# A change to a kernel

A Trainium2 kernel in raw Bass. Each change is traced through the code before it is run; then its result is given, and at the end why.

## The inputs

From the reference program:

~~~python
kernel_name = 'mk_vit_tower_d4_tok_img256_r4_57e772'
~~~

The reference program's inputs, by name, type and shape:

~~~text
x: float32 [128, 64, 64, 3]
L0_tok_input_grid: float32 [64, 64, 2]
L0_tok_P_w: float32 [5, 32]
L0_tok_P_b: float32 [32]
L0_tok_spec_wr: float32 [4, 32, 32, 16, 16]
L0_tok_spec_wi: float32 [4, 32, 32, 16, 16]
L0_tok_conv_w: float32 [4, 32, 32, 3, 3]
L0_tok_conv_b: float32 [4, 32]
L0_tok_Q1_w: float32 [32, 32]
L0_tok_Q1_b: float32 [32]
L0_tok_Q2_w: float32 [32, 1]
L0_tok_Q2_b: float32 [1]
L0_attn_Wq: float32 [64, 64]
L0_attn_bq: float32 [64]
L0_attn_Wk: float32 [64, 64]
L0_attn_bk: float32 [64]
L0_attn_Wv: float32 [64, 64]
L0_attn_bv: float32 [64]
L0_attn_Wl: float32 [64, 64]
L0_attn_bl: float32 [64]
L0_attn_gamma: float32 [64]
L0_attn_beta: float32 [64]
L0_ffn_ln1_w: float32 [64]
L0_ffn_ln2_w: float32 [64]
L0_ffn_wq: float32 [64, 64]
L0_ffn_wk: float32 [32, 64]
L0_ffn_wv: float32 [32, 64]
L0_ffn_wo: float32 [64, 64]
L0_ffn_router_w: float32 [8, 64]
L0_ffn_w1: float32 [8, 170, 64]
L0_ffn_w2: float32 [8, 64, 170]
L0_ffn_w3: float32 [8, 170, 64]
L1_attn_ln1_g: float32 [64]
L1_attn_ln1_b: float32 [64]
L1_attn_qkv_w: float32 [64, 192]
L1_attn_qkv_b: float32 [192]
L1_attn_bias_table: float32 [1023]
L1_attn_scale: float32 []
L1_attn_proj_w: float32 [64, 64]
L1_attn_proj_b: float32 [64]
L1_attn_ln2_g: float32 [64]
L1_attn_ln2_b: float32 [64]
L1_ffn_W1: float32 [64, 256]
L1_ffn_b1: float32 [256]
L1_ffn_Wg: float32 [256, 8]
L1_ffn_bg: float32 [8]
L1_ffn_Wd: float32 [8, 256, 64]
L1_ffn_bd: float32 [8, 64]
L2_attn_ln1_g: float32 [64]
L2_attn_ln1_b: float32 [64]
L2_attn_Wx: float32 [64, 256]
L2_attn_bx: float32 [256]
L2_attn_Wq: float32 [32, 4]
L2_attn_Wk: float32 [32, 4]
L2_attn_Wv: float32 [32, 32]
L2_attn_Wo: float32 [256, 64]
L2_attn_bo: float32 [64]
L2_attn_ln2_g: float32 [64]
L2_attn_ln2_b: float32 [64]
L2_attn_W1: float32 [64, 256]
L2_attn_b1: float32 [256]
L2_attn_W2: float32 [256, 64]
L2_attn_b2: float32 [64]
L2_ffn_sW1: float32 [64, 64]
L2_ffn_sb1: float32 [64]
L2_ffn_sW2: float32 [64, 128]
L2_ffn_sb2: float32 [128]
L2_ffn_sW3: float32 [128, 64]
L2_ffn_sb3: float32 [64]
L2_ffn_eW1: float32 [4, 64, 128]
L2_ffn_eb1: float32 [4, 128]
L2_ffn_eW2: float32 [4, 128, 64]
L2_ffn_eb2: float32 [4, 64]
L2_ffn_eW3: float32 [4, 64, 64]
L2_ffn_eb3: float32 [4, 64]
L2_ffn_gW: float32 [64, 4]
L2_ffn_gb: float32 [4]
L3_attn_Wq: float32 [64, 512]
L3_attn_Wk: float32 [64, 512]
L3_attn_Wv: float32 [64, 512]
L3_attn_Wo: float32 [512, 64]
L3_ffn_Wg: float32 [64, 8]
L3_ffn_bg: float32 [8]
L3_ffn_W1: float32 [8, 64, 128]
L3_ffn_b1: float32 [8, 128]
L3_ffn_W2: float32 [8, 128, 64]
L3_ffn_b2: float32 [8, 64]
~~~

## The kernel

This version passes the check below. Parts that the changes do not touch are left out, as marked.

~~~python
import numpy as np
import concourse.bass as bass
from concourse import mybir
from contextlib import ExitStack
F32 = mybir.dt.float32
ACT = mybir.ActivationFunctionType
ALU = mybir.AluOpType
AX = mybir.AxisListType
IMGS, ROWS, COLS, WID, LAYERS = 128, 64, 64, 32, 4
MX, MY = 16, 16
J = ROWS // 2
PIX = J * COLS
MODES = 2 * MX * MY
CH = 512
PAIRS = IMGS // 2
XT = IMGS * 6 // 128
ET = 2 + XT
# ... lines 18 to 22 left out
def tokenizer_constants():
# ... lines 24 to 28 left out
    for k, (px, py) in enumerate(cls):
# ... lines 30 to 34 left out
        c = np.where(ky == 0, 1.0, 2.0)[:, None, None, None] / (ROWS * COLS)
        row = 2 * np.arange(16)[None, :] + s[:, None]
        ang = 2 * np.pi * (kx[:, None, None, None, None] * row[:, :, None] / ROWS
                           + ky[:, None, None, None] * w / COLS)
        inv[:, :, 0, k], inv[:, :, 1, k] = c * np.cos(ang), -c * np.sin(ang)
    sign = np.where(np.arange(128) // 32 % 2 == 0, 1.0, -1.0).reshape(128, 1)
    return (np.ascontiguousarray(fwd.reshape(128, 4, 4, 2, 128), np.float32),
            np.ascontiguousarray(inv.reshape(128, 4, 2, CH), np.float32),
            np.ascontiguousarray(sign, np.float32), np.eye(128, dtype=np.float32))
def build_tokenizer(nc, x_pairs, grid_rows, embed_w, embed_b, spec_uv, conv_w, conv_b, q1_w, q1_b, q2_w, q2_b,
                    fwd_dram, inv_dram, sign_dram, eye_dram, tok, h_dram, g_dram, m_dram):
    with ExitStack() as ctx:
        sb = lambda n, s: ctx.enter_context(nc.sbuf_tensor(n, s, F32))
        pb = lambda n, k: ctx.enter_context(nc.psum_tensor(n, [128, k, CH], F32))
# ... lines 49 to 55 stand in the diff
        rows_out = [rows_flat_out[:, PIX * u:PIX * u + PIX] for u in range(2)]
        mixed = [rows_flat_out[:, at:at + 2048] for at in (4096, 6144, 0, 2048)]
        x_modes = rows_flat_out[:, 0:8192].rearrange("p (n m) -> p n m", m=MX * MY)
        x_rows = [ap.rearrange("p (a n) -> p a n", a=2) for ap in (rows_flat[:, 0:4160], rows_flat_out[:, 4096:8256])]
        work = sb("work", [128, 4096])
        inverse = work[:, 0:2048].rearrange("p (y g h x) -> p y g h x", y=2, g=4, h=2)
        spectral = work[:, 2048:4096]
        plane_of = [spectra[:, 2304 * t:2304 * t + 2304] if t < 7 else work[:, 0:2304] for t in range(ET)]
        planes = [ap[:, 0:PLANE] for ap in plane_of]
        inner = [ap[:, PITCH + 1:PITCH + 1 + J * PITCH].rearrange("p (j w) -> p j w", w=PITCH)[:, :, 0:COLS]
                 for ap in plane_of]
        by_row = sb("by_row", [128, 2, 1024])
        folded = sb("folded", [128, 2, 2, 4, 128])
        turned_both = sb("turned", [128, 2, 2, 4, 128])
        inv_copy = [sb(f"inv_copy{a}", [128, 2, CH]) for a in range(2)]
        turned = [turned_both[:, q, :, :, :] for q in range(2)]
        modes_out = [rows_flat[:, MODES * t:MODES * t + MODES] for t in range(ET)]
        tok_out = [spectra[:, CH * u:CH * u + CH] for u in range(2)]
        mode_tile = [sb(f"mode_tile{u}", [128, 4, 2, WID]) for u in range(2)]
        fwd = sb("fwd_basis", [128, 4, 4, 2, 128])
        inv = sb("inv_basis", [128, 4, 2, CH])
        eye = sb("eye", [128, 128])
        sign = sb("sign", [128, 1])
        expand_bd = sb("expand_bd", [128, 64])
        embed_t = sb("embed_t", [128, 90])
        x_conv = sb("x_conv", [128, 32])
        conv_bd = sb("conv_bd", [128, 3, 32])
        conv_t = sb("conv_taps", [128, 3, 3, WID])
        conv_bias = sb("conv_bias", [128, 1])
        q1_t = sb("q1_taps", [128, 32])
        q1_bias = sb("q1_bias", [128, 1])
        q1_bias01 = sb("q1_bias01", [128, 1])
        q2_bd = sb("q2_bd", [128, 4])
        q2_bias = sb("q2_bias", [128, 1])
        uv_flat = [sb("uv", [128, 2048])[:], by_row[:].rearrange("p x n -> p (x n)"),
                   folded[:].rearrange("p y x b n -> p (y x b n)"), turned_both[:].rearrange("p q x b n -> p (q x b n)")]
        uv = [ap.rearrange("p (x r y o) -> p x r y o", x=2, r=2, y=MY) for ap in uv_flat]
        zb, ab, tb = pb("zbank", 4), pb("abank", 2), pb("tbank", 2)
        gb = zb[:, 3, :]
        mix_bank = [[zb[:, y, :] for y in range(4)], [ab[:, 0, :], ab[:, 1, :], tb[:, 0, :], tb[:, 1, :]]]
        mix_half = [[zb[:, 0:2, :], zb[:, 2:4, :]], [ab[:, 0:2, :], tb[:, 0:2, :]]]
        xbank = [[zb[:, g, :] for g in range(4)], [ab[:, 0, :], ab[:, 1, :], tb[:, 0, :], tb[:, 1, :]]]
        scratch = lambda name, shape: nc.dram_tensor(name, shape, F32, kind="Internal").ap()
        x_pad = scratch("x_pad", (IMGS, 2, 3, PLANE))
        grid_pad = scratch("grid_pad", (2, 3, PLANE))
        grid_slots = scratch("grid_slots", (4, 3, RUN))
        x_spec = scratch("x_spec", (IMGS, 6, 2, MX * MY))
        grid_spec = scratch("grid_spec", (6, 2, MX * MY))
        m_img = scratch("m_img", (IMGS, 4, 8, CH))
# ... lines 105 to 113 left out
        tile_in = [sem(f"tile_loaded{t}") for t in range(ET)]
# ... lines 115 to 122 left out
        x_conv_done = sem("x_conv_done")
        x_conv_ready = sem("x_conv_ready")
        rows_loaded = [sem(f"rows_loaded{u}") for u in range(2)]
        modes_loaded = [sem(f"modes_loaded{u}") for u in range(2)]
        z_done = sem("z_done")
        z_free = sem("z_added")
        spec_ready = sem("spectral_ready")
        a_done = sem("inverse_done")
        a_copied = sem("inverse_copied")
        l1_done = sem("inverse_summed")
        h_new = sem("h_new")
        flip_done = sem("flip_done")
        turned_copied = sem("turned_copied")
        rows_folded = sem("rows_folded")
# ... lines 137 to 142 stand in the diff
        q1_scaled = sem("q1_scaled")
        q1_leaky = sem("q1_leaky")
        q2_done = sem("q2_done")
        tok_ready = sem("tok_ready")
        tok_stored = [sem(f"tok_stored{u}") for u in range(2)]
        uv_in = [sem(f"uv_loaded{v}") for v in range(4)]
        uv_ready = sem("uv_signed")
        uv_cleared = sem("uv_cleared")
        mix_done = sem("mix_done")
        mixed_act = sem("mixed_copied_act")
        mixed_dve = sem("mixed_copied_dve")
        m_stored = [sem(f"m_stored{v}") for v in range(4)]
        NP = PAIRS // 2
        NZERO = ET + 2 + 7
        LAST = LAYERS - 1
        def need(eng, signal, value):
            if not (isinstance(value, int) and value <= 0):
                eng.wait_ge(signal, value)
        def pe_need(pe, signal, value):
            if not (isinstance(value, int) and value <= 0):
                pe.wait_ge(signal, value)
                pe.nop(nofuse=True)
# ... lines 165 to 167 left out
        def looped(eng, start, end):
            return nc.Fori(start, end, engines=bass.OrderedEngineSet([eng.engine]))
        def over_layer(eng, body):
            body(0)
            with looped(eng, 1, NP - 1) as i:
                body(i)
            body(NP - 1)
        def over_head(eng, body):
            body(0)
            body(1)
            with looped(eng, 2, NP - 1) as i:
                body(i)
            body(NP - 1)
        is_first = lambda n: isinstance(n, int) and n == 0
        is_last = lambda n: isinstance(n, int) and n == PAIRS - 1
        tile_s = lambda t: t if t < 2 else (t - 2) // 3
        x_tiles = x_pairs.rearrange("n (a p) x -> p (n a) x", a=2)
        def sp_embed_loads(sp):
# ... lines 186 to 190 left out
            for t in range(2, ET):
# ... lines 192 to 202 left out
        def sp_store_spectrum(sp, t):
            sp.wait_ge(g_ready, t + 1)
# ... lines 205 to 215 left out
        def sp_expansion(sp):
            for ri in range(2):
                for s in range(2):
                    cols = slice(32 * ri, 32 * ri + 32)
# ... lines 220 to 226 left out
        def sp_late_constants(sp, r):
            column = lambda ap: ap.rearrange("(c o) -> c o", o=1)
            part, at = slice(32 * r, 32 * r + 32), 36 + 3 * r
# ... lines 230 to 251 left out
        def sp_grid_modes(sp):
            sp.wait_ge(g_stored, 16 * 2)
            for g in range(4):
                at = 32 * g + 12
                sp.dma_start(x_modes[at:at + 12, :, :],
                             grid_spec.rearrange("p r m -> (p r) m").unsqueeze(1).broadcast_to([12, 32, MX * MY]))\
                    .then_inc(x_modes_in, 16)
        def sp_embed_stores(sp):
            for t in range(ET):
# ... lines 261 to 263 left out
            sp.wait_ge(pad_stored, 16 * ET)
            sp.wait_ge(g_stored, 16 * ET)
# ... lines 266 to 275 left out
        def sp_x_rows(sp, u, n):
            for dx in range(3):
                for s in range(2):
# ... lines 279 to 281 left out
                    sp.dma_start(x_rows[u][alone:alone + 3, :, 0:SPAN],
                                 x_pad[bass.ds(2 * n, 2), 1 - s, :, start:start + SPAN].rearrange("a c x -> c a x"))\
                        .then_inc(x_rows_in[u], 16)
                    sp.dma_start(x_rows[u][both:both + 6, :, 0:SPAN],
                                 x_pad[bass.ds(2 * n, 2), :, :, PITCH + dx:PITCH + dx + SPAN].rearrange("a r c x -> (r c) a x"))\
                        .then_inc(x_rows_in[u], 16)
        def sp_h_rows(sp, u, n):
            for h in range(2):
                at = COLS + PIX // 2 * h
                sp.dma_start(rows_in[u][:, at:at + PIX // 2].rearrange("c (p x) -> c p x", p=4),
                             h_in[bass.ds(n, 1), h, :, :, :].rearrange("n c p x -> (n c) p x")).then_inc(rows_loaded[u], 16)
        def sp_conv_weights(sp, l):
            layer = lambda dy: conv_w[bass.ds(l, 1), dy, :, :, :].rearrange("l c x o -> (l c) x o")
            for a in range(2):
                for s in range(2):
                    at = 32 * (2 * a + s)
                    for so in range(2):
                        sp.dma_start(conv_t[at:at + 32, :, so, :], layer(s - so + 1)).then_inc(conv_in, 16)
                    sp.dma_start(conv_t[at:at + 32, :, 2, :], layer(0 if s else 2)).then_inc(conv_in, 16)
            for k in range(4):
                sp.dma_start(conv_bias[32 * k:32 * k + 32, :],
                             conv_b[bass.ds(l, 1), :].rearrange("l (c o) -> (l c) o", o=1)).then_inc(conv_in, 16)
        NCONV = 16
        def sp_store_rows(sp, u, n, layers):
            sp.wait_ge(h_new, 2 * (layers + n) + 2)
            sp.wait_ge(zeroed, NZERO)
            for p in range(4):
                sp.dma_start(h_sec[bass.ds(n, 1), p, :, :, :].rearrange("n c g x -> (n c) g x"),
                             rows_out[u][32 * p:32 * p + 32, :].rearrange("c (g x) -> c g x", g=4))\
                    .then_inc(h_stored[u], 16)
        def sp_store_tokens(sp, u, n):
            sp.wait_ge(tok_ready, n + 1)
            sp.wait_ge(zeroed, NZERO)
            for k in range(4):
                for h in range(2):
                    sp.dma_start(tok[bass.ds(2 * n + k // 2, 1), k % 2, 16 * h:16 * h + 16, :].rearrange("g (p j) w -> (g p) j w", p=4),
                                 tok_out[u][k:k + 97:32, 256 * h:256 * h + 256].rearrange("p (j w) -> p j w", w=COLS))\
                        .then_inc(tok_stored[u], 16)
        def sp_load_modes(sp, u, n):
            for a in range(2):
                sp.dma_start(mode_tile[u][:, :, a, :],
                             m_img[bass.ds(2 * n + a, 1), :, :, :].rearrange("n k b (m o) -> (n b m) k o", o=WID))\
                    .then_inc(modes_loaded[u], 16)
        def sp_load_weights(sp, l, a):
            v = a % 4
            if a >= 4:
                sp.wait_ge(mix_done, 8 * l + a - 3)
                sp.wait_ge(zeroed, NZERO)
            elif a == 0:
                sp_need(sp, mix_done, 8 * l)
            elif a == 1:
                sp.wait_ge(cols_folded, 2 * (ET + PAIRS * l))
                sp.wait_ge(zeroed, NZERO)
            elif a == 2:
                sp.wait_ge(flip_done, 2 * (ET + PAIRS * l))
                sp.wait_ge(zeroed, NZERO)
            else:
                sp.wait_ge(fwd_done, 2 * (ET + PAIRS * l))
                sp.wait_ge(zeroed, NZERO)
            for px in range(2):
                sp.dma_start(uv[v][64 * px:64 * px + 64, px, :, :, :].rearrange("p r y o -> p (r y o)"),
                             spec_uv[bass.ds(l, 1), 8 * px + a, :, :].rearrange("l p n -> (l p) n")).then_inc(uv_in[v], 16)
        def sp_store_mixed(sp, l, a):
            sp.wait_ge(mixed_act, 8 * l + a + 1)
            sp.wait_ge(zeroed, NZERO)
            sp.wait_ge(mixed_dve, 8 * l + a + 1)
# ... lines 348 to 360 stand in the diff
                sp.wait_ge(slots_stored, 16 * 4)
                sp_grid_rows(sp, 0)
                sp_x_rows(sp, 0, 0)
            else:
                for u in range(2):
                    sp_need(sp, h_stored[u], 64 * NP * l)
                sp_need(sp, pads_zeroed, l)
                sp_h_rows(sp, 0, 0)
                sp_h_rows(sp, 1, 1)
            sp_store_mixed(sp, l, 7)
            for v in range(4):
                sp.wait_ge(m_stored[v], 16 * 2 * (l + 1))
                sp.wait_ge(zeroed, NZERO)
            sp_load_modes(sp, 0, 0)
            if kind == "first":
                sp_grid_rows(sp, 1)
                sp_x_rows(sp, 1, 1)
        def sp_layer(sp, l, kind):
            layers = PAIRS * l
            rows = sp_x_rows if kind == "first" else sp_h_rows
            def body(i):
                for u in range(2):
# ... lines 383 to 389 left out
                    if kind == "last":
                        if not (isinstance(n, int) and n < 3):
# ... lines 392 to 395 left out
                    if isinstance(n, int) and n == PAIRS - 2:
                        sp_load_weights(sp, l + 1, 0)
# ... lines 398 to 404 left out
            for a in range(1, 4):
                sp_load_weights(sp, l + 1, a)
# ... lines 407 to 409 left out
        def _(sp):
            sp_embed_loads(sp)
            sp.wait_ge(zeroed, NZERO)
            for t in range(ET):
# ... lines 414 to 416 left out
            sp_load_weights(sp, 0, 0)
# ... lines 418 to 421 left out
            sp_mix(sp, 0, "first")
            sp_layer(sp, 0, "first")
# ... lines 424 to 431 left out
            sp.wait_ge(g_stored, 16 * ET)
            for v in range(4):
                sp.wait_ge(m_stored[v], 16 * 2 * LAYERS)
        @block.gpsimd
        def _(pool):
            for t in range(2):
                nc.gpsimd.memset(planes[t], 0.0).then_inc(zeroed, 1)
                pool.wait_ge(zeroed, 2 * t + 1)
                nc.gpsimd.memset(inner[t], 1.0).then_inc(zeroed, 1)
            for t in range(2, ET):
                nc.gpsimd.memset(planes[t], 0.0).then_inc(zeroed, 1)
            nc.gpsimd.memset(expand_bd[:], 0.0).then_inc(zeroed, 1)
            nc.gpsimd.memset(embed_t[:], 0.0).then_inc(zeroed, 1)
            nc.gpsimd.memset(q2_bd[:], 0.0).then_inc(zeroed, 1)
            nc.gpsimd.memset(conv_bd[:], 0.0).then_inc(zeroed, 1)
# ... lines 447 to 452 stand in the diff
                v = by_row[:].rearrange("p x (j v w) -> p (x j) v w", v=2, w=COLS // 2)
                for y, op in ((0, ALU.add), (1, ALU.subtract)):
# ... lines 455 to 465 stand in the diff
            if a == 0:
                pe.wait_ge(modes_loaded[u], 32 * (i + NP * l + 1))
                pe.nop(nofuse=True)
            pe_need(pe, a_copied, 2 * n + a)
            for s in range(2):
                for k in range(4):
                    for p in range(4):
                        last = nc.tensor.matmul(ab[32 * p:32 * p + 32, s, 128 * k:128 * k + 128], mode_tile[u][:, k, a, :],
                                                inv[:, k, s, 128 * p:128 * p + 128], start=True, stop=True)
            last.then_inc(a_done, 1)
        def pe_x_conv(pe, u, i, l):
            n = 2 * i + u + PAIRS * l
            pe_need(pe, z_free, 2 * n)
            pe.wait_ge(x_rows_in[u], 192 * (i + 1))
            pe.nop(nofuse=True)
            if isinstance(n, int) and n < 2:
                pe_need(pe, grid_rows_in[u], 96)
            for a in range(2):
                if a == 1:
                    pe.wait_ge(g_ready, ET + n - 1)
                    pe.nop(nofuse=True)
                planes_of = x_rows[u][:, a, 0:J * PITCH].rearrange("p (h q j w) -> p q h j w", h=2, q=4, w=PITCH)
                for p in range(4):
                    for s in range(2):
                        part = slice(64 * s, 64 * s + 54)
# ... lines 491 to 493 left out
        def pe_conv(pe, u, i, kind, l, head=()):
            n = 2 * i + u + PAIRS * l
            pe_need(pe, z_free, 2 * n)
            pe.wait_ge(rows_loaded[u], 32 * (i + NP * (l - 1) + 1))
            pe.nop(nofuse=True)
            SHIFTED = ((1, slice(0, COLS), slice(0, COLS)), (0, slice(1, COLS), slice(0, COLS - 1)),
                       (2, slice(0, COLS - 1), slice(1, COLS)))
# ... lines 501 to 503 left out
            for so in range(2):
                if so == 1 and len(head) > 1:
                    pe_q2(pe, head[1])
                if so == 1 and kind != "last":
                    pe.wait_ge(g_ready, ET + n - 1)
                    pe.nop(nofuse=True)
                for dx, out, src in SHIFTED:
                    for p in range(4):
                        for a in range(2):
                            part = slice(64 * a, 64 * a + 64)
# ... lines 514 to 517 left out
            for dx, out, src in SHIFTED:
                for p in range(4):
                    for a in range(2):
                        for s in range(2):
                            part = slice(32 * (2 * a + s), 32 * (2 * a + s) + 32)
# ... lines 523 to 526 left out
        def pe_flip(pe, g, q, tile=False):
            pe.wait_ge(cols_folded, 2 * g + q + 1)
            pe.nop(nofuse=True)
            pe_need(pe, turned_copied, 2 * g + q)
# ... lines 531 to 537 left out
        def pe_forward(pe, n, before, layers, q):
            g = n + before
            pe.wait_ge(turned_copied, 2 * g + q + 1)
            pe.nop(nofuse=True)
            if q == 0:
                pe_need(pe, z_free, 2 * (layers + n) + (2 if is_last(n) else 3))
            for p in range(4):
                for s in range(2):
                    for x in range(2):
                        last = nc.tensor.matmul(by_mode(gb[64 * x:64 * x + 64, 0:256])[:, :, :, q, :],
# ... lines 548 to 551 left out
        def pe_tile_forward(pe, t, q):
            pe.wait_ge(turned_copied, 2 * t + q + 1)
            pe.nop(nofuse=True)
            if q == 0:
                pe_need(pe, g_ready, t - 1)
# ... lines 557 to 562 left out
        def pe_q1(pe, u, m, r):
            if r == 0:
                pe.wait_ge(h_new, 2 * (PAIRS * LAST + m) + 2)
                pe.nop(nofuse=True)
                pe_need(pe, tok_ready, m)
            pe_need(pe, q1_leaky, 2 * m + r)
            for k in range(4):
                for p in range(2):
                    part = slice(32 * (2 * r + p), 32 * (2 * r + p) + 32)
                    last = nc.tensor.matmul(tb[32 * k:32 * k + 32, p, :], q1_t[part, :], rows_out[u][part, CH * k:CH * k + CH],
# ... lines 573 to 575 left out
        def pe_q2(pe, m):
            pe.wait_ge(q1_leaky, 2 * m + 2)
            pe.nop(nofuse=True)
# ... lines 579 to 581 left out
        def pe_pair(pe, u, i, kind, l):
            n = 2 * i + u
            before, layers = ET + PAIRS * l, PAIRS * l
# ... lines 585 to 591 left out
            if kind == "first":
                pe_x_conv(pe, u, i, l)
            elif kind == "last" and late:
                pe_conv(pe, u, i, kind, l, (n - 1,) if isinstance(n, int) and n < 2 else (n - 1, n - 2))
# ... lines 596 to 612 left out
        def pe_last(pe, kind, l):
            before, layers = ET + PAIRS * l, PAIRS * l
# ... lines 615 to 624 left out
        def _(pe):
# ... lines 626 to 631 left out
            def expand(i):
                if i == 0:
                    pe.wait_ge(expand_in, 16 * 15)
                    pe.wait_ge(x_modes_in, 16 * 8)
                    pe.wait_ge(g_ready, ET)
                    pe.wait_ge(turned_copied, 2 * ET)
                elif i >= 2:
                    pe.wait_ge(expand_act, i - 1)
                    pe.wait_ge(expand_dve, i - 1)
                pe.nop(nofuse=True)
                for px in range(2):
                    for g in range(4):
                        rows = slice(32 * g, 32 * g + 24)
                        last = nc.tensor.matmul(xbank[i % 2][g][64 * px:64 * px + 64, :], expand_bd[rows, :],
                                                x_modes[rows, 4 * i:4 * i + 4, 128 * px:128 * px + 128], start=True, stop=True)
                last.then_inc(expanded, 1)
            def mix(l, first):
                if first:
                    for i in range(8):
                        expand(i)
                    pe.wait_ge(expand_act, 8)
                    pe.wait_ge(expand_dve, 8)
# ... lines 654 to 659 stand in the diff
                    pe.wait_ge(uv_ready, 16 * l + 2 * a + 2)
                    pe.nop(nofuse=True)
                    if a in (1, 2, 3):
                        pe.wait_ge(uv_cleared, 6 * l + 2 * a)
                        pe.nop(nofuse=True)
                    pe_need(pe, mixed_act, 8 * l + a - 1)
                    pe_need(pe, mixed_dve, 8 * l + a - 1)
                    for y in range(MY):
                        out = mix_bank[a % 2][y // 4][:, 128 * (y % 4):128 * (y % 4) + 128]
                        last = nc.tensor.matmul(out.rearrange("p (x r o) -> p x r o", x=2, r=2),
                                                g_img[:, :, 16 * a + y], uv[a % 4][:, :, :, y, :], start=True, stop=True)
                    last.then_inc(mix_done, 1)
            def mix_out(l):
                pe.wait_ge(mixed_act, 8 * (l + 1))
                pe.nop(nofuse=True)
                pe.wait_ge(mixed_dve, 8 * (l + 1))
                pe.nop(nofuse=True)
                pe.wait_ge(conv_in, 64 + 16 * NCONV * l)
                pe.nop(nofuse=True)
            pe.wait_ge(basis_in, 32)
            for t in range(ET + 1):
# ... lines 681 to 684 left out
                if t < ET:
# ... lines 686 to 689 left out
            pe.nop(nofuse=True)
# ... lines 691 to 695 left out
            pe_need(pe, x_conv_ready, 1)
            run("first", 0)
# ... lines 698 to 701 left out
            mix(LAST, False)
            mix_out(LAST)
            run("last", LAST)
        @block.scalar
        def _(act):
            def inverse_copy(n, a):
                act.wait_ge(a_done, 2 * n + a + 1)
                need(act, l1_done, 2 * n + a - 1)
                nc.scalar.activation(inv_copy[a][:], ab[:], ACT.Identity).then_inc(a_copied, 1)
            def turned_copy(g, q):
                act.wait_ge(flip_done, 2 * g + q + 1)
                need(act, fwd_done, 2 * g + q - 1)
                nc.scalar.activation(turned[q].rearrange("p x b n -> p x (b n)"), tb[:], ACT.Identity)\
# ... lines 715 to 730 stand in the diff
                nc.scalar.activation(by_row[:, r, :].rearrange("p (b n) -> p b n", b=2), tb[:], ACT.Identity,
                                     bias=q1_bias01[:], scale=0.01).then_inc(q1_scaled, 1)
            def tokens(u, m, i):
                act.wait_ge(q2_done, m + 1)
                need(act, tok_stored[u], 128 * i)
                nc.scalar.activation(tok_out[u], tb[:, 0, :], ACT.Identity, bias=q2_bias[:]).then_inc(tok_ready, 1)
            def pair(u, i, kind, l):
                n, layers = 2 * i + u, PAIRS * l
                late = not is_first(n)
                def next_inverse(a):
                    if not is_last(n):
                        inverse_copy(n + 1 + layers, a)
                if is_first(n):
                    inverse_copy(n + layers, 0)
                    inverse_copy(n + layers, 1)
                if kind == "last":
                    if not (isinstance(n, int) and n < 2):
# ... lines 748 to 755 left out
                g = n - 1 + ET + layers
# ... lines 757 to 764 left out
            def run(kind, l):
                def body(i):
                    for u in range(2):
                        pair(u, i, kind, l)
                (over_head if kind == "last" else over_layer)(act, body)
                if kind != "last":
                    for q in range(2):
                        turned_copy(PAIRS - 1 + ET + PAIRS * l, q)
                    modes_copy(1, PAIRS - 1, l, NP - 1)
                else:
                    tokens(0, PAIRS - 2, NP - 1)
                    scaled(PAIRS - 1, 0)
                    scaled(PAIRS - 1, 1)
                    tokens(1, PAIRS - 1, NP - 1)
            def mix(l, first):
                if first:
# ... lines 781 to 788 stand in the diff
                    need(act, m_stored[a % 4], 16 * (2 * l + a // 4))
                    nc.scalar.activation(mixed_of(a, 0), mix_half[a % 2][0].rearrange("p b (y x n) -> p (b y) x n", y=4, x=2),
                                         ACT.Identity).then_inc(mixed_act, 1)
            def layer(l, kind):
                mix(l, kind == "first")
                if kind == "first":
                    act.wait_ge(x_conv_done, 1)
                    for s in range(2):
                        part = slice(64 * s, 64 * s + 54)
                        last = nc.scalar.activation(x_conv[part, :], ab[part, 0, 0:32], ACT.Identity)
                    last.then_inc(x_conv_ready, 1)
                run(kind, l)
            for t in range(ET):
                for q in range(2):
                    turned_copy(t, q)
                act.wait_ge(fwd_done, 2 * t + 2)
                nc.scalar.activation(modes_out[t], zb[:, 2 + t % 2, :], ACT.Identity).then_inc(g_ready, 1)
            layer(0, "first")
            with act.Fori(1, LAST) as l:
                layer(l, "mid")
            act.wait_ge(q_ready, 1)
            layer(LAST, "last")
        @block.vector
        def _(dve):
# ... lines 813 to 826 left out
            def new_rows(u, n, kind, l, i):
                g = n + PAIRS * l
                need(dve, h_stored[u], 64 * (NP * l + i) if kind != "last" else 64 * NP * LAST)
                if kind != "last":
                    dve.wait_ge(rows_folded, ET + g - 1)
# ... lines 832 to 835 left out
                for k, a in enumerate((1, 0)):
                    half = slice(1024 * a, 1024 * a + 1024)
# ... lines 838 to 847 left out
            def fold_rows(g, up, low, out):
                need(dve, cols_folded, 2 * g)
                nc.vector.tensor_tensor(out[0], up, low, ALU.add)
                nc.vector.tensor_tensor(out[1], up, low, ALU.subtract).then_inc(rows_folded, 1)
            def fold_cols(g):
                dve.wait_ge(rows_folded, g + 1)
                v = by_row[:].rearrange("p x (j v w) -> p (x j) v w", v=2, w=COLS // 2)
                for y, op in ((0, ALU.add), (1, ALU.subtract)):
                    need(dve, flip_done, 2 * g + y - 1)
                    nc.vector.tensor_tensor(folded[:, y, :, :, :].rearrange("p x b (j w) -> p (x b j) w", w=COLS // 2),
                                            v[:, :, 0, :], v[:, :, 1, :], op).then_inc(cols_folded, 1)
            def fold_tile(t):
                dve.wait_ge(tile_in[t], 16)
                dve.wait_ge(zeroed, ET + 2)
                out = [by_row[:, x, :].rearrange("p (j w) -> p j w", w=COLS) for x in range(2)]
                fold_rows(t, inner[t][:, 0:16, :], inner[t][:, 16:32, :], out)
                fold_cols(t)
            def fold_pair(u, n, layers):
# ... lines 866 to 868 left out
                fold_rows(ET + layers + n, halves[:, 0, :, :], halves[:, 1, :, :], out)
# ... lines 870 to 905 left out
                def body(i):
                    for u in range(2):
                        pair(u, i, kind, l)
                (over_head if kind == "last" else over_layer)(dve, body)
                if kind == "last":
                    for r in range(2):
                        head(PAIRS - 1, r)
            def clear(v):
                for x in range(2):
                    nc.vector.memset(uv_flat[v][64 * x:64 * x + 64, 1024 * (1 - x):1024 * (1 - x) + 1024], 0.0)\
                        .then_inc(uv_cleared, 1)
            def mix(l, first):
                if first:
# ... lines 919 to 926 stand in the diff
                    for u in range(2):
                        nc.vector.memset(rows_in[u][:, 0:COLS], 0.0)
                        last = nc.vector.memset(rows_in[u][:, COLS + PIX:PADDED], 0.0)
                    last.then_inc(pads_zeroed, 1)
                for a in range(9):
                    if a < 8:
                        v = a % 4
                        if a == 1:
                            dve.wait_ge(cols_folded, 2 * (ET + PAIRS * l))
                            clear(v)
                        elif a == 2:
                            dve.wait_ge(flip_done, 2 * (ET + PAIRS * l))
                            clear(v)
                        elif a == 3:
                            dve.wait_ge(fwd_done, 2 * (ET + PAIRS * l))
                            clear(v)
                        dve.wait_ge(uv_in[v], 32 * (2 * l + a // 4 + 1))
                        for x in range(2):
                            part = slice(64 * x, 64 * x + 64)
# ... lines 946 to 953 left out
            for t in range(ET):
# ... lines 955 to 960 left out
            run("first", 0)
# ... lines 962 to 970 left out
R = range(U)
# ... lines 972 to 993 left out
    c["before"] = np.tile((e[None, :] < e[:, None]).astype(np.float32).reshape(1, 64), (128, 1))
# ... lines 995 to 1011 left out
def block_weights(i):
# ... lines 1013 to 1109 left out
    w["l2f_g"], w["l2f_gb"] = both(i[a + "gW"]), row(i[a + "gb"])
# ... lines 1111 to 1124 left out
    out, at, where = np.zeros((128, total), np.float32), 0, {}
# ... lines 1126 to 1192 left out
    def sem(self, stage, who):
        return self.sems[stage, who]
    def count(self, stage, who, step, u, it):
        return it * self.period[stage, who] + (self.steps[stage, who].index(step) * U + u + 1)
class Engine:
    def __init__(self, signals, who, eng, stage, it, apart=False):
        self.s, self.who, self.eng, self.stage, self.it, self.apart = signals, who, eng, stage, it, apart
        self.left = len(signals.steps[stage, who]) * U if (stage, who) in signals.steps else 0
    def need(self, who, step, u):
        self.eng.wait_ge(self.s.sem(self.stage, who), self.s.count(self.stage, who, step, u, self.it))
        if self.apart:
            self.eng.nop(nofuse=True)
# ... lines 1205 to 1211 left out
def build_blocks(nc, tok, out_dram, weights_dram, consts_dram, where_w, where_c):
    with ExitStack() as ctx:
        sb = lambda n, s: ctx.enter_context(nc.sbuf_tensor(n, s, F32))
        sem = lambda n: ctx.enter_context(nc.semaphore(n))
        wts = sb("weights", [128, weights_dram.shape[1]])
        cst = sb("constants", [128, consts_dram.shape[1]])
# ... lines 1218 to 1221 left out
        hl = sb("hl", [64, TOKENS])
        hx = sb("hx", [128, TOKENS // 128, 64])
        bn = sb("bn", [64, 24])
        per = lambda n, s: [sb(f"{n}{u}", s) for u in R]
# ... lines 1226 to 1231 left out
        xs = sb("x_stacked", [128, T, U, 64])
        xTs = sb("xT_stacked", [128, BLK])
        gs = sb("gates_stacked", [128, T, 40])
        small = sb("small", [128, U, 224])
        small_b = sb("small_b", [128, U, 224])
        spare = sb("spare", [128, 32])
# ... lines 1238 to 1249 left out
        lo, hi = slice(0, 64), slice(64, 128)
# ... lines 1251 to 1262 left out
        def moments_vector(d, tag, src, first=None):
            for u in R:
                if first:
                    first(u)
# ... lines 1267 to 1271 left out
            for u in R:
                d.need("dve", tag + ".stats", u)
                d.eng.nop(nofuse=True)
# ... lines 1275 to 1286 left out
        def ln_vector(d, tag, src, dst, first=None, out=None):
            moments_vector(d, tag, src, first)
# ... lines 1289 to 1334 left out
        def stacked_scalar(a, tag, scale=None, bias=None):
# ... lines 1336 to 1341 left out
            a.done_both(nc.scalar.activation(xTs[:], B[0][0][:], ACT.Identity, **kw))
# ... lines 1343 to 1353 left out
        at = lambda t: 128 * (2 * (t % 2) + t // 2)
# ... lines 1355 to 1361 left out
        def halves_scalar(a, tag, scale):
            for u in R:
                a.need("pe", tag + ".flip", u)
                a.done(nc.scalar.activation(x2(u), B[u][0][:, 0:256], ACT.Identity, scale=W(scale)), tag + ".xT", u)
# ... lines 1366 to 1389 left out
        def rank_vector(d, score, n, k, before, after, to=None):
# ... lines 1391 to 1448 left out
        def attn_scalar(a, name, scale, weight=1.0):
            a.need("pe", "q", 1)
            a.done_both(nc.scalar.activation(Q[0][:], B[0][1][:], ACT.Identity, bias=W(name + "_bq")))
# ... lines 1452 to 1454 left out
            a.done_both(nc.scalar.activation(a_pT.rearrange("p t n -> p (t n)"), B[1][2][:], ACT.Identity, scale=weight))
            a.need("pe", "attended", 1)
            a.done_both(nc.scalar.activation(a_oT[:].rearrange("p (t n c) -> p n t c", t=T, n=2),
                                             banks[0][:, 1:3, 0:256].rearrange("p n (t c) -> p n t c", t=T), ACT.Identity))
# ... lines 1459 to 1540 left out
        def l0a_scalar(a):
            for g in R:
                a.need("pe", f"flip{g}", 1)
                a.done_both(nc.scalar.activation(g_xT[g], B[g][0][:], ACT.Identity))
            for g in R:
                a.need("pe", f"q{g}", 1)
                a.done_both(nc.scalar.activation(g_q[g], B[g][1][:], ACT.Identity, bias=W("l0a_bq")))
# ... lines 1548 to 1550 left out
            for g in R:
                a.need("pe", f"pT{g}", 1)
                a.done_both(nc.scalar.activation(g_pT[g].rearrange("p t n -> p (t n)"), B[g][2][:], ACT.Identity))
            for g in R:
                a.need("pe", f"attended{g}", 1)
                a.done_both(nc.scalar.activation(g_o[g].rearrange("p (t n c) -> p n t c", t=T, n=2),
                                                 banks[g][:, 0:2, 0:256].rearrange("p n (t c) -> p n t c", t=T),
                                                 ACT.Identity))
# ... lines 1559 to 1563 left out
        def l0a_vector(d):
# ... lines 1565 to 1572 left out
            for g in R:
                for u in R:
                    d.need("dve", f"x.stats{g}", u)
                    d.eng.nop(nofuse=True)
# ... lines 1577 to 1619 left out
            for g in R:
                for u in R:
                    d.done(V.tensor_tensor(hx[:, bass.ds(T * token_block(d.it, g, u), T), :], gh[g][u][:],
                                           g_xs[g][:, :, u, :], ALU.add), f"hx{g}", u)
            for g in R:
                for u in R:
                    d.need("pe", f"hl{g}", u)
                    d.done(V.tensor_scalar(hl[:, bass.ds(BLK * token_block(d.it, g, u), BLK)], B[g][2 + u][lo, :],
# ... lines 1628 to 1642 left out
        def l0b_vector(d):
            for g in R:
                for u in R:
                    d.done(V.tensor_scalar(g_n[g][u][lo, :], hl[:, bass.ds(BLK * token_block(d.it, g, u), BLK)], bn[:, 17:18],
                                           bn[:, 20:21], ALU.add, ALU.mult), f"normed{g}", u)
            for g in R:
                for u in R:
                    home = hx[:, bass.ds(T * token_block(d.it, g, u), T), :]
# ... lines 1651 to 1653 left out
        two = lambda ap: ap.rearrange("p (n c) -> p n c", n=2)
# ... lines 1655 to 1663 left out
        def l0f_tensor(p):
# ... lines 1665 to 1684 left out
            for u in R:
                p.need("act", "v", u)
                p.need("dve", "k", u)
                for b in range(BATCHES):
                    o = slice(64 * (b % 2), 64 * (b % 2) + 64)
                    for g in range(4):
                        rows = slice(32 * g, 32 * g + 32)
# ... lines 1692 to 1707 left out
            for u in R:
                p.need("act", "pT0", u)
                p.need("dve", "pT1", u)
                for b in range(BATCHES):
                    for i in range(2):
                        for odd, part in enumerate((lo, hi)):
                            o = slice(64 * odd + 32 * i, 64 * odd + 32 * i + 32)
# ... lines 1715 to 1740 left out
            for j in range(NTILE + 1):
                if j < NTILE:
                    cols = slice(128 * j, 128 * j + 128)
# ... lines 1744 to 1764 left out
            for u in R:
                p.need("act", "yT", u)
                half = slice(64 * u, 64 * u + 64)
# ... lines 1768 to 1771 left out
        def l0f_scalar(a):
# ... lines 1773 to 1777 left out
            for u in R:
                a.need("pe", "v", u)
                a.done(nc.scalar.activation(two(A16[u][:, 512:1024]), banks[u][:, 0:2, 0:256], ACT.Identity), "v", u)
            exp_scalar(a, f_e, 0.25)
            for u in R:
                a.need("pe", "pT0", u)
                a.done(nc.scalar.activation(pT[u][:, 0:4, :].rearrange("p t n -> p (t n)"), B[u][0][:], ACT.Identity),
                       "pT0", u)
            for u in R:
                a.need("pe", "attended", u)
                a.done(nc.scalar.activation(o4(u)[lo, :], B[u][2][lo, :], ACT.Identity), "oT0", u)
# ... lines 1789 to 1794 left out
            for u in R:
                a.need("pe", "gatesT", u)
                a.done(nc.scalar.activation(gT(u), B[u][3][32 * u:32 * u + 8, :], ACT.Identity), "gatesT", u)
# ... lines 1798 to 1803 left out
            for u in R:
                a.need("pe", f"down{NTILE - 1}", u)
                a.done(nc.scalar.activation(yT(u), B[u][0][64 * u:64 * u + 64, :], ACT.Identity), "yT", u)
        def l0f_vector(d):
            h0 = [hx[:, bass.ds(T * blk(d.it, u), T), :] for u in R]
            def ready0(u):
                d.eng.wait_ge(sig.sem("l0b", "dve"), sig.count("l0b", "dve", "h1", U - 1, ITERS // 2 - 1))
            moments_vector(d, "x", h0, first=ready0)
# ... lines 1812 to 1884 left out
        def small_softmax(d, src, n, after, exp_step, at=96, who="pe", by_half=lambda ap: ap):
            m, s = slice(80, 84), slice(84, 88)
# ... lines 1887 to 1904 left out
        def small_exp(a, n, step, at=96):
# ... lines 1906 to 1924 left out
        def l1a_vector(d):
# ... lines 1926 to 1935 left out
            ln_vector(d, "o", x, r, first=lambda u: d.need("dve", "proj", u))
# ... lines 1937 to 1963 left out
        def expert_scalar(a, k, bank, bias, kept):
            for u in R:
                a.need("pe", f"y{k}", u)
                a.done(nc.scalar.activation(kept(u, k), bank(u)[:], ACT.Identity, bias=W(bias)[:, k:k + 1]), f"ye{k}", u)
# ... lines 1968 to 2016 left out
        def l1f_scalar(a):
# ... lines 2018 to 2026 left out
            a.done_both(nc.scalar.activation(f_lg, B[1][0][lo, :], ACT.Identity, bias=W("l1f_bg")))
# ... lines 2028 to 2031 left out
            a.done_both(nc.scalar.activation(f_yT, B[0][2][:], ACT.Identity))
# ... lines 2033 to 2128 left out
        def l2a_scalar(a):
# ... lines 2130 to 2134 left out
            for u in R:
                a.need("pe", "hid0", u)
                a.done(nc.scalar.activation(H[u][:, 0, :], B[u][1][:], ACT.Identity, bias=W("l2a_bx")[:, 0:1]), "hid0", u)
            a.need("pe", "qk", 1)
            a.done_both(nc.scalar.activation(a2_raw, B[0][3][:], ACT.Identity))
# ... lines 2140 to 2142 left out
            for u in R:
                a.need("pe", "v", u)
                for b in range(2):
                    last = nc.scalar.activation(a2_v(u)[:, 2 * b:2 * b + 2, :], tf(B[u][1 + b][:], 2), ACT.Identity)
                a.done(last, "v", u)
            for u in R:
                a.need("pe", "kT", u)
                a.need("pool", "zeros", u)
                for k in range(2):
                    for part in (lo, hi):
                        last = nc.scalar.activation(spread(u, a2_k4, k, part), of(B[0][3][:], u)[part, k:T:2, 32:64],
                                                    ACT.Identity)
                a.done(last, "k4", u)
            for u in R:
                a.need("pe", "q4T", u)
                a.done(nc.scalar.activation(Q[u][:], B[u][1][:], ACT.Identity), "q4T", u)
            for u in R:
                a.need("pe", "o0", u)
                a.done(nc.scalar.activation(a2_o(u)[:, 0, :], B[u][2][:], ACT.Identity), "o0", u)
# ... lines 2162 to 2171 left out
            a.done_both(nc.scalar.activation(a2_yT, B[0][0][:], ACT.Identity, bias=W("l2a_fb2")))
        def l2a_vector(d):
# ... lines 2174 to 2231 left out
            ln_vector(d, "f", x, r, first=lambda u: d.need("dve", "fx", u), out=x_of)
# ... lines 2233 to 2293 left out
        def l2f_scalar(a):
# ... lines 2295 to 2317 left out
            a.done_both(nc.scalar.activation(e_yT, B[0][0][:], ACT.Identity, bias=W("l2f_sb3")))
# ... lines 2319 to 2366 left out
        def l3a_tensor(p):
# ... lines 2368 to 2373 left out
            def heads_tensor(k):
                cols = slice(128 * k, 128 * k + 128)
# ... lines 2376 to 2430 left out
        def l3a_scalar(a):
# ... lines 2432 to 2435 left out
            for t in (2, 0):
                for u in R:
                    a.need("pe", f"v{t}", u)
                    a.done(nc.scalar.activation(V8(u)[:, t, :], B[u][t][:], ACT.Identity), f"v{t}", u)
            for k in range(4):
                for u in R:
                    a.need("pe", f"q{k}", u)
                    a.done(nc.scalar.activation(Q[u][:], B[u][0][:], ACT.Identity), f"q{k}", u)
# ... lines 2444 to 2527 left out
        def l3f_scalar(a):
# ... lines 2529 to 2540 left out
            a.done_both(nc.scalar.activation(m_yT, B[0][1][:], ACT.Identity))
# ... lines 2542 to 2565 left out
        first = where_w["l0a_beta"][1] + where_w["l0a_beta"][2]
# ... lines 2567 to 2569 left out
        def _(sp):
            sp.dma_start(cst[:], consts_dram).then_inc(loaded, 16)
            sp.dma_start(wts[:, 0:first], weights_dram[:, 0:first]).then_inc(loaded, 16)
# ... lines 2573 to 2577 left out
            sp.dma_start(wts[:, first:], weights_dram[:, first:]).then_inc(rest, 16)
            with sp.Fori(1, ITERS // 2) as it:
                for g in R:
                    for u in R:
                        sp.wait_ge(sig.sem("l0a", "dve"), sig.count("l0a", "dve", f"hx{g}", u, it) - sig.count("l0a", "dve", f"hx{g}", u, 1) + sig.count("l0a", "dve", f"hx{g}", u, 0))
                        sp.wait_ge(ready, 1)
                        sp.dma_start(gh[g][u][:], tiles[bass.ds(token_block(it, g, u), 1)].rearrange("b p t f -> (b p) t f"))\
                            .then_inc(h_in[g][u], 16)
            with sp.Fori(0, ITERS) as it:
                for u in R:
                    sp.wait_ge(sig.sem(STAGES[-1], "dve"), sig.count(STAGES[-1], "dve", "h", u, it))
                    sp.wait_ge(ready, 1)
                    sp.dma_start(outs[bass.ds(blk(it, u), 1)].rearrange("b p t f -> (b p) t f"), h[u][:])\
# ... lines 2591 to 2603 left out
        def _(pe):
# ... lines 2605 to 2610 left out
            with nc.Fori(0, ITERS, engines=bass.OrderedEngineSet([pe.engine]), hint_back_edge=True) as it:
# ... lines 2612 to 2655 left out
def tokenizer_inputs(i):
# ... lines 2657 to 2662 left out
    d["spec_uv"] = np.concatenate([np.concatenate([wr, wi], 2).reshape(LAYERS, MX, 64, CH),
                                   np.concatenate([wi, wr], 2).reshape(LAYERS, MX, 64, CH)], 3)
# ... lines 2665 to 2668 left out
def kernel(**inputs):
# ... lines 2670 to 2678 left out
    out = nc.dram_tensor("out_0_dram", (IMGS, ROWS, COLS), F32, kind="ExternalOutput").ap()
    scratch = lambda name, shape: nc.dram_tensor(name, shape, F32, kind="Internal").ap()
    tokens = scratch("tokens", (IMGS, ROWS, COLS))
    build_tokenizer(nc, a["x_pairs"], a["grid_rows"], a["embed_w"], a["embed_b"], a["spec_uv"], a["conv_w"],
                    a["conv_b"], a["q1_w"], a["q1_b"], a["q2_w"], a["q2_b"], a["fwd"], a["inv"], a["tw"], a["eye"],
                    tokens.rearrange("g (j s) w -> g s j w", s=2),
                    scratch("h_rows", (PAIRS, 2, 2, WID, PIX)), scratch("g_modes", (2, WID, 2, 4, IMGS, MX * MY // 4)),
# ... lines 2686 to 2690 left out
~~~

## The check

Each version is built for the chip and then run in the instruction-level simulator with its race detector on. The run must end, and the outputs must be finite and agree with the reference within bounds. A version can fail by a data race, a semaphore race, a deadlock, NaN or inf, wrong values, a read of memory that it has not written, or a refusal by the build. The simulator fills memory that was never written with NaN and refuses most reads of bytes that still belong to an earlier tile. The race detector takes semaphore waits and drains, with what follows from them, as order. Queue order serves between TensorE's matmuls and transposes, except in the row-tile case below; on another engine it does not order a compute instruction's write after an earlier compute instruction's read, whatever the distance. It also counts as data races, when nothing orders them, two engines on one PSUM bank and 32-partition quadrant, reads included; two matmuls from different row tiles of one tiling mode into one bank and quadrant; and two Pool instructions in which different Q7 cores both read or both write the same 16 partitions, the cores being counted from each operand's start partition. A wait on an engine's compute instruction covers its earlier compute instructions. Most reads of SBUF or PSUM bytes last written under another tensor's name are refused, padding included.

## Change 1, to the kernel above

~~~diff
--- before.py
+++ after.py
@@ -49,7 +49,8 @@
         sem = lambda n: ctx.enter_context(nc.semaphore(n))
         PADDED = PIX + 2 * COLS
         spectra = sb("spectra", [128, IMGS * 128])
-        g_img = spectra[:].rearrange("p (n m) -> p n m", n=IMGS)
+        g_img = spectra[:].rearrange("p (m n) -> p n m", n=IMGS)
+        placed = sb("placed", [128, 2 * MX * MY // 2])
         rows_flat = sb("rows_in", [128, 2 * PADDED])
         rows_in = [rows_flat[:, PADDED * u:PADDED * u + PADDED] for u in range(2)]
         rows_flat_out = sb("rows_out", [128, 2 * PIX + 4160])
@@ -137,6 +138,7 @@
         cols_folded = sem("cols_folded")
         fwd_done = sem("fwd_done")
         g_ready = sem("g_ready")
+        g_placed = sem("g_placed")
         h_stored = [sem(f"h_stored{u}") for u in range(2)]
         g_stored = sem("g_stored")
         q1_done = sem("q1_done")
@@ -348,13 +350,16 @@
             sp.wait_ge(zeroed, NZERO)
             sp.dma_start(m_img[:, :, a, :], mixed[a % 4].rearrange("p (k x) -> p k x", k=4)).then_inc(m_stored[a % 4], 16)
         def sp_mix(sp, l, kind):
+            if kind == "first":
+                for a in range(1, 4):
+                    sp_load_weights(sp, l, a)
             for a in range(8):
-                if a >= 4 or (a >= 1 and kind == "first"):
-                    sp_load_weights(sp, l, a)
                 if kind == "first" and a in (1, 2, 3, 4):
                     sp_slot(sp, a - 1)
                 if a >= 1:
                     sp_store_mixed(sp, l, a - 1)
+                if 1 <= a <= 4:
+                    sp_load_weights(sp, l, a + 3)
                 if kind == "first" and a >= 4:
                     sp_late_constants(sp, a - 4)
             if kind == "first":
@@ -447,6 +452,18 @@
             nc.gpsimd.memset(rows_flat[:, MODES * ET:], 0.0).then_inc(zeroed, 1)
             nc.gpsimd.memset(rows_flat_out[:], 0.0).then_inc(zeroed, 1)
             nc.gpsimd.memset(uv_flat[0], 0.0).then_inc(zeroed, 1)
+            def place(n, l):
+                pool.wait_ge(g_ready, ET + PAIRS * l + n + 1)
+                pool.nop(nofuse=True)
+                for x in range(2):
+                    for a in range(2):
+                        at = 64 * x + 32 * a
+                        for r in range(2):
+                            part = slice(64 * x + 32 * r, 64 * x + 32 * r + 32)
+                            image = g_img[part, 2 * n + a, :] if isinstance(n, int) else \
+                                g_img[part, bass.ds(2 * n + a, 1), :].rearrange("p n m -> p (n m)")
+                            last = nc.gpsimd.tensor_copy(image, placed[at:at + 32, 128 * r:128 * r + 128])
+                last.then_inc(g_placed, 1)
             def fold_cols(g):
                 pool.wait_ge(rows_folded, g + 1)
                 pool.nop(nofuse=True)
@@ -455,11 +472,19 @@
                     need(pool, flip_done, 2 * g + y - 1)
                     nc.gpsimd.tensor_tensor(folded[:, y, :, :, :].rearrange("p x b (j w) -> p (x b j) w", w=COLS // 2),
                                             v[:, :, 0, :], v[:, :, 1, :], op).then_inc(cols_folded, 1)
-            with looped(pool, 0, PAIRS) as n:
-                fold_cols(ET + n)
+            def layer(l):
+                need(pool, g_placed, PAIRS * l)
+                fold_cols(ET + PAIRS * l)
+                with looped(pool, 1, PAIRS) as n:
+                    need(pool, g_placed, PAIRS * l + n - 1)
+                    fold_cols(ET + PAIRS * l + n)
+                    pool.wait_ge(cols_folded, 2 * (ET + PAIRS * l + n) + 2)
+                    place(n - 1, l)
+                pool.wait_ge(cols_folded, 2 * (ET + PAIRS * l + PAIRS))
+                place(PAIRS - 1, l)
+            layer(0)
             with pool.Fori(1, LAST) as l:
-                with looped(pool, 0, PAIRS) as n:
-                    fold_cols(ET + PAIRS * l + n)
+                layer(l)
         section = lambda ap: ap.rearrange("c (h j w) -> c h j w", h=2, w=COLS)
         def pe_inverse(pe, u, i, l, a):
             n = 2 * i + u + PAIRS * l
@@ -654,6 +679,7 @@
                 else:
                     pe_need(pe, z_free, 2 * PAIRS * l)
                     pe_need(pe, g_ready, ET + PAIRS * l)
+                    pe_need(pe, g_placed, PAIRS * l)
                     pe_need(pe, a_copied, 2 * PAIRS * l)
                     pe_need(pe, turned_copied, 2 * (ET + PAIRS * l))
                 for a in range(8):
@@ -715,16 +741,8 @@
                     .then_inc(turned_copied, 1)
             def modes_copy(u, n, l, i):
                 act.wait_ge(fwd_done, 2 * (ET + PAIRS * l + n) + 2)
-                act.nop(nofuse=True)
-                for x in range(2):
-                    for a in range(2):
-                        at = 64 * x + 32 * a
-                        for r in range(2):
-                            part = slice(64 * x + 32 * r, 64 * x + 32 * r + 32)
-                            image = g_img[part, 2 * n + a, :] if isinstance(n, int) else \
-                                g_img[part, bass.ds(2 * n + a, 1), :].rearrange("p n m -> p (n m)")
-                            last = nc.scalar.activation(image, gb[at:at + 32, 128 * r:128 * r + 128], ACT.Identity)
-                last.then_inc(g_ready, 1)
+                need(act, g_placed, PAIRS * l + n)
+                nc.scalar.activation(placed[:], gb[:, 0:256], ACT.Identity).then_inc(g_ready, 1)
             def scaled(m, r):
                 act.wait_ge(q1_done, 2 * m + r + 1)
                 need(act, q1_leaky, 2 * m + r - 1)
@@ -781,8 +799,9 @@
                     for i in range(8):
                         act.wait_ge(expanded, i + 1)
                         for g in range(2):
-                            at = 128 * (32 * g + 4 * i)
-                            last = nc.scalar.activation(spectra[:, at:at + CH], xbank[i % 2][g], ACT.Identity)
+                            at = 32 * g + 4 * i
+                            last = nc.scalar.activation(g_img[:, at:at + 4, :], xbank[i % 2][g].rearrange("p (n m) -> p n m", n=4),
+                                                        ACT.Identity)
                         last.then_inc(expand_act, 1)
                 for a in range(8):
                     act.wait_ge(mix_done, 8 * l + a + 1)
@@ -919,8 +938,8 @@
                     for i in range(8):
                         dve.wait_ge(expanded, i + 1)
                         for g in range(2, 4):
-                            at = 128 * (32 * g + 4 * i)
-                            last = nc.vector.tensor_copy(spectra[:, at:at + CH], xbank[i % 2][g])
+                            at = 32 * g + 4 * i
+                            last = nc.vector.tensor_copy(g_img[:, at:at + 4, :], xbank[i % 2][g].rearrange("p (n m) -> p n m", n=4))
                         last.then_inc(expand_dve, 1)
                 else:
                     need(dve, z_done, PAIRS * l)
~~~

### Trace

1. Hunks in order.
   - `g_img` becomes a mode-major view of `spectra`; `placed` [128, 256] fp32 is new.
   - Semaphore `g_placed` is new.
   - `sp_mix` issues weight loads 1..3 up front in the first layer, and load a+3 after store a-1 for a = 1..4.
   - Pool gains `place(n, l)`: eight 32-partition copies from `placed` into `g_img`.
   - Pool's fold loops become `layer(l)`, with folds and places interleaved.
   - PE `mix` waits on `g_placed` for later layers.
   - ACT `modes_copy` becomes one copy, `gb[:, 0:256]` to `placed`.
   - ACT and DVE expansion copies write through `g_img[:, at:at + 4, :]`.

2. Space. MX*MY = 256, ET = 8 and PADDED = 2176.
   - Large tensors in bytes: spectra 65536, rows_in 17408, rows_out 33024, work 16384, by_row, folded and turned 24576, inv_copy 8192, mode_tile 2048, fwd and inv 32768, uv 8192. Together they make 208128.
   - Small ones: eye 512, sign 4, expand_bd 256, embed_t 360, x_conv 128, conv_bd 384, conv_t 1152, q1_t 128, q2_bd 16, three further biases and q1_bias01 16. Together 2956.
   - The total is 211084, and 212108 with `placed`. Rounding small tensors to 32 bytes adds about 180, giving about 212288. The Trainium skill's SBUF page leaves about 208 KiB usable, so it fits by about 500 bytes on the printed allocations.

3. Layout. Element (n, m) now sits at 128*m + n. Expansion i = 0, g = 1 writes images 32..35; i = 7, g = 3 writes 124..127. The old code gave the same images through `128 * (32 * g + 4 * i)`. The input view `(n m)`, n = 4, is [128, 4, 128], equal to the output. PE reads `g_img[:, :, 16 * a + y]`, now 128 adjacent elements. ACT owns images 0..63 and DVE 64..127, so their interleaved bytes are disjoint.

4. Does a strided expansion write hit planes still in use? Copy i = 0 now touches nearly all of `spectra`, hence planes 0..6. PE's first expansion waits for `x_modes_in` 128, `g_ready` 8 and `turned_copied` 16. The latter cover DVE's tile folds. SP's `pad_stored` wait at `16 * ET` stands before the last four of the eight loads that `x_modes_in` 128 counts; the exact calls are left out. The old copies at i = 0 already overwrote parts of four planes under the same waits.

5. Can `"p n m -> p (n m)"` merge when n has size 1 and step 1, while m has step 128? The strides do not chain. The passing weight load merges `"l p n -> (l p) n"`, where l has step 16*64*1024 and p spans only 64*1024, so a size-1 dim merges regardless. Closed by that line.

6. Contents of `placed`. PE writes `gb[64 * x:64 * x + 64, 0:256]` for both x, so all 128 partitions and 256 columns exist before `fwd_done` reaches 2*(ET+64l+n)+2. The eight Pool copies use the same `at`, `part`, r and image indices as the removed ACT copies. Pool reads SBUF only, which is legal; ACT alone reads PSUM.

7. Is `placed` reused safely? `modes_copy` n waits for `g_placed` ≥ 64l+n, thus place(n-1). At l = 0, n = 0 the wait is skipped and nothing has read it. At l = 1, n = 0 it asks 64, the previous layer's last place. place(n) waits for `g_ready` ≥ 8+64l+n+1, exactly that ACT copy. `last.then_inc(g_placed, 1)` is on the eighth copy, and the check lets a wait on a compute instruction cover earlier compute instructions of the engine.

8. Q7 cores. fold_cols uses 128 partitions, so core 4 takes 64..79; a copy starting at 64 gives those to core 0. That would race if unordered.
   - Fold then place: at n = 1, `pool.wait_ge(cols_folded, 2 * (ET + PAIRS * l + n) + 2)` asks 20 at l = 0, both folds of pair 1. At n = 63 it asks 144. After the loop the wait is 2*(8+64) = 144 again, already met.
   - Place then fold: fold n is preceded by place(n-2), and the wait asks 64l+n-1, the count after place(n-2). For n = 1, 64l+0 holds. A new layer's first fold asks 64l, covering place(63).
   - Memsets before the first place are covered by the pool's own `cols_folded` increments.
   - Between copies inside place, starts are 0, 32, 64, 96 with 32 rows, so each 16-row chunk always belongs to the same core. Consecutive places are equally consistent, and their images differ.

9. Deadlock? Fold n needs place(n-2), hence `modes_copy` n-2, hence forward n-2, whose folds precede. place(n-1) needs fold n and `modes_copy` n-1. `modes_copy` n-1 needs place(n-2), which stands earlier on Pool. `modes_copy` n needs place(n-1); it follows `fwd_done` n, so fold n is already complete. Fold n, y = 1 needs flips of n-1 only. At n = 63, place(62) follows fold 63, `modes_copy` 63 follows place(62), and place(63) ends the layer. No cycle appears in the printed lines; part of `pe_pair` is left out.

10. `g_img` across engines. PE mix l reads after `g_placed` 64l and `g_ready` 8+64l. Pool's first write of layer l follows `g_ready`, which follows `fwd_done` of layer l, issued on PE after the mix. LAST = 3 asks 192 and Pool runs layers 0, 1, 2, giving exactly 192. `tok_out`, aliasing `spectra`, is written after `q2_done`, which follows PE's wait for 192.

11. PSUM bank `gb`: `g_ready` still marks the end of ACT's read, with one increment per pair, so PE's `ET + n - 1` waits keep their meaning.

12. SP order. Loads 1..3 wait for `cols_folded` 16, `flip_done` 16 and `fwd_done` 16, all from the embed phase, independent of SP slots. Loop a = 1: store 0 waits for `mixed_act` 1, then load 4 waits for `mix_done` 1, already true. Loop a = 4: store 3, load 7 waits `mix_done` 4. Loop a = 7: store 6, and store 7 follows. `mix_done` a implies DVE already passed `uv_in` for that slot, so increments on `uv_in[v]` stay ordered with its waits. ACT's a = 4 needs `m_stored[0]` 16 from store 0, issued at loop 1. No inversion results.

13. Weighing. The riskiest new access is Pool's 32-partition copies beside its 128-partition folds. They are closed by the `cols_folded` wait before each place and the `g_placed` wait before each fold. Space is tight but fits. Remaining doubt lies in omitted PE lines and the SBUF total. The forecast is a pass.

Verdict before the run: it passes the check (chance of passing: 82 in 100).

### Result

The version passed the check.

## Why change 1 passed

A near version failed with a data race:

~~~text
RaceCondition: Serialization hazard (Pool instruction with Q7 core 2 writing SBUF partitions 32-47 then Pool instruction with Q7 core 0 writing SBUF partitions 32-47): the earlier instruction is Pool instruction #26 and engine Pool is only synchronized with Pool instructions through #24 when the current instruction issues; two Q7 cores both reading, or both writing, the same 16 SBUF partitions at the same time can corrupt data and hang the Pool engine (seen on trn2 hardware). Make the Pool engine wait for the earlier instruction's completion before it issues the current one.
Earlier instruction:
[cut]
~~~

From that version to this one:

~~~diff
--- before.py
+++ after.py
@@ -474,8 +474,12 @@
                                             v[:, :, 0, :], v[:, :, 1, :], op).then_inc(cols_folded, 1)
             def layer(l):
+                need(pool, g_placed, PAIRS * l)
                 fold_cols(ET + PAIRS * l)
                 with looped(pool, 1, PAIRS) as n:
+                    need(pool, g_placed, PAIRS * l + n - 1)
                     fold_cols(ET + PAIRS * l + n)
+                    pool.wait_ge(cols_folded, 2 * (ET + PAIRS * l + n) + 2)
                     place(n - 1, l)
+                pool.wait_ge(cols_folded, 2 * (ET + PAIRS * l + PAIRS))
                 place(PAIRS - 1, l)
             layer(0)
~~~

The easiest place to break is Pool's mix of operand starts. `fold_cols` writes 128 partitions from start 0, so core 2 has 32-47. In `place`, the copies with `part` starting at 32 give 32-47 to core 0. The rule comes from the message and the check: two Pool instructions in which different cores write the same 16 partitions need a completion wait or an explicit drain between them. The Trainium skill's GPSIMD page agrees that consecutive Pool instructions are no barrier between cores.

`place(0, 0)` waits for `g_ready` 9, which covers the folds of pair 0 only. The folds of pair 1 are issued just before it. The line `pool.wait_ge(cols_folded, 2 * (ET + PAIRS * l + n) + 2)` asks 20 at l = 0, n = 1, so both have completed. After the loop the wait asks 144.

The near version lacks these lines. Its message has core 2, then core 0, writing 32-47, with Pool synchronised through #24 against earlier #26. The pair is cut: likely the second fold of pair 1 and the first copy into partitions 32-63. The opposite direction, copy then fold, is held by `need(pool, g_placed, PAIRS * l + n - 1)` and, at a layer's start, `need(pool, g_placed, PAIRS * l)`. No run of a version lacking only those is shown.

On a chip. No chip run of this version is shown, and a pass in the simulator leaves that open.

The trace in hindsight. The forecast was right. Step 8 decided it: it set fold cores against copy cores and closed both directions with the added waits. Recounted, 20, 144, 64l+n-1, the 192 of step 10 and the 212108 bytes of step 2 all hold. Step 4 rested on left-out SP calls for the order of pad stores before expansion, and step 9 on a partly hidden `pe_pair`. The pass settles those doubts, and the fit of SBUF, for the build and simulator only.

To carry over. When Pool copies starting at partition 32, 64 or 96 are placed among full 128-partition Pool instructions, map cores from each operand's start and look for a completion wait in both directions, since a wait on another engine's progress may cover only an older Pool instruction.
